# A change to a kernel

A Trainium2 kernel in raw Bass. Each change is traced through the code before it is run; then its result is given, and at the end why.

## The inputs

The reference program's inputs, by name, type and shape:

~~~text
x: float32 [32, 64, 256]
ctx_1024: float32 [32, 64, 128]
fside_BxSx2_0: float32 [32, 64, 2]
L0_xattn_Wq: float32 [256, 256]
L0_xattn_Wkv: float32 [128, 512]
L0_xattn_Wout: float32 [256, 256]
L0_xattn_bout: float32 [256]
L0_ffn_gamma: float32 [256]
L0_ffn_beta: float32 [256]
L0_ffn_mu: float32 [256, 16, 128]
L0_ffn_scale: float32 [1]
L0_ffn_W1: float32 [16, 256, 64]
L0_ffn_b1: float32 [16, 64]
L0_ffn_W2: float32 [16, 64, 256]
L0_ffn_b2: float32 [16, 256]
~~~

## The kernel

This version passes the check below. Parts that the changes do not touch are left out, as marked.

~~~python
import concourse.bass as bass
from concourse import mybir
from contextlib import ExitStack
F32 = mybir.dt.float32
F32R = mybir.dt.float32r
ALU = mybir.AluOpType
ACT = mybir.ActivationFunctionType
AX = mybir.AxisListType
P = 128
BATCH, SEQ, DIM, CDIM = 32, 64, 256, 128
TILES = BATCH * SEQ // P
KD = DIM // P
HEADS, HD = 32, 8
EXPERTS, SLOTS, HID = 16, 128, 64
ES = EXPERTS * SLOTS
AHEAD = 4
BANK = 512
LN_EPS = 1e-5
L2_EPS = 1e-12
ROPE_FREQ = (1.0, 0.01)
SAFE = 80.0
GROUPS = 4
HC = HID + 1
def wait(eng, sem, value):
    if isinstance(value, int) and value <= 0:
        return
    eng.wait_ge(sem, value)
def build(nc, x, ctx_in, pos, Wq, Wkv, Wout, bout, gamma, beta, mu, scale, W1, b1, W2, b2, out):
    ctx = ExitStack()
    with ctx:
        def sb(name, *shape, dt=F32):
            return ctx.enter_context(nc.sbuf_tensor(name, list(shape), dt))
        def split(name, *shape):
            return sb(name + "_h", *shape, dt=F32R), sb(name + "_l", *shape, dt=F32R)
        def sem(name):
            return ctx.enter_context(nc.semaphore(name))
# ... lines 37 to 72 left out
        vb = sb("vb", P, 2, 2, 2, 272)
        mx = sb("mx", P, GROUPS, 8)
        pb = sb("pb", P, 2, GROUPS, 8, SEQ)
        pT = sb("pT", P, 16, P)
        rc = sb("rc", P, DIM)
# ... lines 78 to 90 left out
        bank = [ctx.enter_context(nc.psum_tensor(f"bank{i}", [P, BANK], F32)) for i in range(8)]
# ... lines 92 to 142 left out
        k1_ready = sem("k1_ready")
# ... lines 144 to 197 left out
        def row(v, n):
            return v.rearrange("(a d) -> a d", a=1).broadcast_to([P, n])
        PER = BANK // (2 * HC)
        HG = [range(i, min(i + PER, EXPERTS)) for i in range(0, EXPERTS, PER)]
        GG = [(HG[i][0], HG[min(i + 1, len(HG) - 1)][-1] + 1) for i in range(0, len(HG), 2)]
        NB = (6, 7, 5, 6)
        LB = (0, 1, 2, 5)
        HB = (4, 5, 3)
        def flat(t):
            return t[:].rearrange("p a b -> p (a b)")
# ... lines 208 to 217 left out
        XW = EXPERTS * 2 * HC
# ... lines 219 to 226 left out
            def load_ctx(t, p):
                wait(sp, xT_filled, t - 1)
                sp.dma_start(ctile[:, p, :], ctx_d[:, t, :]).then_inc(ctx_loaded[p], 16)
            def store(t, p):
                sp.wait_ge(yo_ready, t + 1)
                sp.dma_start(out_d[:, t, :], yo[:, p, :]).then_inc(stored[p], 16)
# ... lines 233 to 267 left out
        def _(pool):
# ... lines 269 to 276 left out
            pool.wait_ge(consts_pool, 4)
            def rsqrt(a, r, tmp, step, base):
                n = r.shape[1]
                g.tensor_tensor(tmp[0], a, mhalf[:, 0:n], ALU.pow).then_inc(step, 1)
                g.tensor_tensor(tmp[2], a, mhalf[:, 0:n], ALU.mult).then_inc(step, 1)
                pool.wait_ge(step, base + 1)
                g.tensor_tensor(tmp[1], tmp[0], tmp[0], ALU.mult).then_inc(step, 1)
                pool.wait_ge(step, base + 3)
                g.tensor_tensor(tmp[1], tmp[1], tmp[2], ALU.mult).then_inc(step, 1)
                pool.wait_ge(step, base + 4)
                g.tensor_tensor(tmp[1], tmp[1], threehalf[:, 0:n], ALU.add).then_inc(step, 1)
                pool.wait_ge(step, base + 5)
                return g.tensor_tensor(r, tmp[0], tmp[1], ALU.mult)
            def norm_x(t, p):
                g.tensor_tensor(xc[:, p, :], xa[:, t, :], ln1[:, 4, t].unsqueeze(1).broadcast_to([P, DIM]),
                                ALU.subtract).then_inc(xc_done, 1)
                pool.wait_ge(xc_done, t + 1)
                wait(pool, xT_filled, t - 1)
                g.tensor_tensor(xn[:, p, :], xc[:, p, :], ln1[:, 6, t].unsqueeze(1).broadcast_to([P, DIM]),
                                ALU.mult).then_inc(xn_ready, 1)
                g.tensor_tensor(xa[:, t, :], xa[:, t, :], boutb[:], ALU.add).then_inc(xb_ready, 1)
            def deviations(L, t0, t1, step, base, done):
                rsqrt(L[:, 5, t0:t1], L[:, 6, t0:t1], (L[:, 1, t0:t1], L[:, 3, t0:t1], L[:, 7, t0:t1]), step, base)\
                    .then_inc(done, 1)
            def split_pool(raw, halves, base, done):
                high, low = halves
                g.tensor_copy(high, raw).then_inc(split_step, 1)
                pool.wait_ge(split_step, base + 1)
                g.tensor_tensor(low, raw, high.bitcast(F32), ALU.subtract).then_inc(done, 1)
            pool.wait_ge(var1_ready, 1)
            deviations(ln1, 0, AHEAD, r1_step, 0, r1_ready)
            pool.wait_ge(small_loaded, 32)
            pool.wait_ge(r1_ready, 1)
            for t in range(AHEAD):
                norm_x(t, t % 2)
            pool.wait_ge(var1_ready, 2)
            deviations(ln1, AHEAD, TILES, r1_step, 5, r1_ready)
            pool.wait_ge(r1_ready, 2)
            pool.wait_ge(mu_loaded, 16)
            for k in range(KD):
                g.tensor_tensor(musq[k], mu_raw[:, k, :], mu_raw[:, k, :], ALU.mult).then_inc(musq_ready, 1)
            pool.wait_ge(musq_ready, 2)
            g.tensor_tensor(musq[0], musq[0], musq[1], ALU.add).then_inc(musq_ready, 1)
            with pool.Fori(2, 5) as i:
                for p in range(2):
                    norm_x(i * 2 + p, p)
            pool.wait_ge(muss_clamped, 1)
            R = [mu_r[:, i, :] for i in range(5)]
            rsqrt(R[0], R[1], (R[2], R[3], R[4]), mur_step, 0).then_inc(mur_ready, 1)
            pool.wait_ge(mur_ready, 1)
            g.tensor_tensor(diag, ident[:].unsqueeze(1).broadcast_to([P, EXPERTS, P]),
                            R[1].unsqueeze(2).broadcast_to([P, EXPERTS, P]), ALU.mult).then_inc(diag_ready, 1)
            pool.wait_ge(rb_ready, 4)
            for k in range(KD):
                with pool.Fori(5 + k, 6 + k) as i:
                    for p in range(2):
                        norm_x(i * 2 + p, p)
                g.tensor_tensor(mu_raw[:, k, :], mu_raw[:, k, :], mu_rb, ALU.mult).then_inc(muscale_step, 1)
                pool.wait_ge(muscale_step, k + 1)
                split_pool(mu_raw[:, k, :], [h[:, k, :] for h in mun], k, mu_ready)
            with pool.Fori(7, TILES // 2) as i:
                for p in range(2):
                    norm_x(i * 2 + p, p)
            pool.wait_ge(w12_loaded, 48)
            split_pool(w1_raw, [flat(h) for h in w1], 2, w12_ready)
            split_pool(w2_raw, [flat(h) for h in w2], 3, w12_ready)
            pool.wait_ge(w12_ready, 2)
            g.memset(w12f[:, 0:XW], 0.0).then_inc(xw_step, 1)
            pool.wait_ge(xw_step, 1)
            for b in range(2):
                g.memset(xw[64 * b:64 * b + 64, :, b * HC + HID:b * HC + HC], 1.0).then_inc(xw_const, 1)
            pool.wait_ge(xw_const, 2)
            pool.wait_ge(var_ready, 1)
            deviations(ln2, 0, TILES - 4, r2_step, 0, r2_ready)
            def affine(t, p):
                pool.wait_ge(z_ready, t + 1)
                g.tensor_tensor(xl[:, p, :], xl[:, p, :], gammab, ALU.mult).then_inc(aff_step, 1)
                pool.wait_ge(aff_step, t + 1)
                g.tensor_tensor(xl[:, p, :], xl[:, p, :], betab, ALU.add).then_inc(xl_ready, 1)
            def row_scale(t, p):
                s = sm2[:, p, :]
                pool.wait_ge(ss_clamped, t + 1)
                rsqrt(s[:, 0:1], s[:, 3:4], (s[:, 1:2], s[:, 2:3], s[:, 4:5]), rn_step, t * 6).then_inc(rn_step, 1)
                pool.wait_ge(rn_step, t * 6 + 6)
                wait(pool, e_ready, (t - 1) * 4)
                g.tensor_tensor(rn[:, p:p + 1], s[:, 3:4], scaleb[:], ALU.mult).then_inc(rn_ready, 1)
            pool.wait_ge(wb_loaded, 64)
            affine(0, 0)
            row_scale(0, 0)
            affine(1, 1)
            for t in range(2):
                row_scale(t + 1, 1 - t)
                affine(t + 2, t)
                if t == 0:
                    pool.wait_ge(var_ready, 2)
                    deviations(ln2, TILES - 4, TILES, r2_step, 5, r2_ready)
            with pool.Fori(1, TILES // 2 - 1) as i:
                for p in range(2):
                    row_scale(i * 2 + p + 1, 1 - p)
                    affine(i * 2 + p + 2, p)
            row_scale(TILES - 1, 1)
        @block.scalar
        def _(act):
            a = nc.scalar
            act.wait_ge(ang_ready, 1)
            a.activation(ang[:], ang[:], ACT.Sin).then_inc(sin_ready, 1)
            act.wait_ge(wqkv_loaded, 32)
            a.copy(flat(wqkv[0]), flat(wqkv_raw)).then_inc(wqkv_step, 1)
            def exp_group(t, p, gr):
                act.wait_ge(sub_done, t * 4 + gr + 1)
                a.activation(pb[:, p, gr], pb[:, p, gr], ACT.Exp, scale=HD ** -0.5).then_inc(p_ready, 1)
            def pT_copy(t, gr):
                act.wait_ge(pT_filled, t * 4 + gr + 1)
                a.copy(pT[:, 4 * gr:4 * gr + 4, :].rearrange("p a b -> p (a b)"), bank[6 + gr % 2][:])\
                    .then_inc(pT_ready, 1)
            def v_copy(t, p):
                act.wait_ge(v_filled, t + 1)
                wait(act, o_filled, t - 1)
                for b in range(2):
                    for j in range(2):
                        src = bank[6][64 * b:64 * b + 64, 0:DIM].rearrange(
                            "p (m r j d) -> p r m j d", m=8, r=2, j=2)[:, :, :, j, :]
                        dst = vb[64 * j:64 * j + 64, p, b, :, 0:256].rearrange(
                            "p r (m c) -> p r m c", c=32)[:, :, :, 8 * j:8 * j + 8]
                        a.copy(dst, src).then_inc(v_ready, 1)
            def q_copy(t):
                act.wait_ge(kq_filled, t * 2 + 2)
                a.copy(qT[:], bank[3][:, 0:DIM].rearrange("p (j n) -> p j n", j=2)).then_inc(q_ready, 1)
            def k1_copy(t):
                for j in range(4):
                    a.activation(kT[:, 1, j, :], bank[3][:, DIM:DIM + P], ACT.Copy, scale=hmask[:, j:j + 1])\
                        .then_inc(k1_ready, 1)
            def xT_high(t):
                act.wait_ge(xT_filled, t + 1)
                a.copy(flat(xT[0]), bank[7][:, 0:3 * P]).then_inc(xT_split, 1)
            def step(s, p, before=True, after=True, ahead=True):
                for g0 in (0, 2):
                    if before:
                        for gr in (g0, g0 + 1):
                            pT_copy(s - 1, gr)
                    for gr in (g0, g0 + 1):
                        exp_group(s, p, gr)
                if after:
                    v_copy(s + 1, 1 - p)
                    q_copy(s + 1)
                    if ahead:
                        xT_high(s + 2)
                    k1_copy(s + 1)
            act.wait_ge(consts_dve, 4)
            xT_high(0)
            v_copy(0, 0)
            xT_high(1)
            act.wait_ge(hmask_step, 2)
            q_copy(0)
            k1_copy(0)
            step(0, 0, before=False)
            step(1, 1)
            with act.Fori(1, 4) as i:
                for p in range(2):
                    step(i * 2 + p, p)
            for c in range(4):
                act.wait_ge(rb_filled, c + 1)
                a.copy(mu_rb[:, c * BANK:(c + 1) * BANK], bank[NB[c]][:]).then_inc(rb_ready, 1)
            with act.Fori(4, TILES // 2 - 1) as i:
                for p in range(2):
                    step(i * 2 + p, p)
            step(TILES - 2, 0, ahead=False)
            step(TILES - 1, 1, after=False, ahead=False)
            def sumsq(t, p):
                act.wait_ge(xl_ready, t + 1)
                a.activation(sq, xl[:, p, :], ACT.Square, accum_out=ss[:, p:p + 1]).then_inc(ss_ready, 1)
            def slot_exps(t, p):
                act.wait_ge(rn_ready, t + 1)
                wait(act, es_ready, t)
                for c in range(4):
                    act.wait_ge(l_filled, t * 4 + c + 1)
                    a.activation(eb[:, 4 * c:4 * c + 4, :].rearrange("p a b -> p (a b)"), bank[LB[c]][:], ACT.Exp,
                                 scale=rn[:, p:p + 1], bias=nshift[:]).then_inc(e_ready, 1)
            def eT_copy(t, groups):
                for gr in groups:
                    act.wait_ge(eT_filled, t * 4 + gr + 1)
                    a.copy(eT[:, 4 * gr:4 * gr + 4, :].rearrange("p a b -> p (a b)"),
                           bank[(6, 7, 0, 1)[gr]][:]).then_inc(eT_act, 1)
            def gelus(t):
                for i, (e0, e1) in enumerate(GG):
                    act.wait_ge(hn_ready, t * len(HG) + min(2 * i + 2, len(HG)))
                    a.activation(hb[:, e0:e1], hb[:, e0:e1], ACT.Gelu).then_inc(h_ready, 1)
            def gT_high(t):
                for c in range(2):
                    act.wait_ge(g_filled, t * 2 + c + 1)
                    a.copy(gT[0][:, 4 * c:4 * c + 4, :].rearrange("p a b -> p (a b)"), bank[(6, 3)[c]][:])\
                        .then_inc(gT_split, 1)
            def ffn_step(s, p, last=False, sums=True):
                eT_copy(s, range(4) if last else (0, 2))
                gelus(s)
                if not last:
                    slot_exps(s + 1, 1 - p)
                gT_high(s)
                if sums:
                    sumsq(s + 2, p)
            act.wait_ge(shift_ready, 1)
            act.wait_ge(w12_ready, 2)
            sumsq(0, 0)
            for gr in range(2):
                pT_copy(TILES - 1, gr)
            slot_exps(0, 0)
            for gr in range(2, 4):
                pT_copy(TILES - 1, gr)
            sumsq(1, 1)
            with act.Fori(0, TILES // 2 - 1) as i:
                for p in range(2):
                    ffn_step(i * 2 + p, p)
            ffn_step(TILES - 2, 0, sums=False)
            ffn_step(TILES - 1, 1, last=True, sums=False)
        @block.vector
        def _(dve):
            v = nc.vector
            v.memset(vb[:].rearrange("p a b c d -> p (a b c d)"), 0.0).then_inc(consts_dve, 1)
            v.memset(hone[:].rearrange("p a b -> p (a b)"), 0.0).then_inc(consts_dve, 1)
            dve.wait_ge(consts_dve, 2)
            for b in range(2):
                hv = hone[64 * b:64 * b + 64].rearrange("p r (q j d) -> p r q j d", q=2, j=2)
                for r in range(2):
                    m = v.memset(hv[:, r, r, b, :], 1.0)
                m.then_inc(consts_dve, 1)
            def moments(st, L, t0, t1, var_scale, var_bias, step, base, done):
                L = [L[:, i, t0:t1] for i in range(8)]
                st = [st[:, t0:t1, i] for i in range(6)]
                v.tensor_tensor(L[0], st[1], st[4], ALU.add).then_inc(step, 1)
                v.tensor_tensor(L[1], st[1], st[4], ALU.subtract).then_inc(step, 1)
                v.tensor_tensor(L[2], st[2], st[5], ALU.add).then_inc(step, 1)
                dve.wait_ge(step, base + 3)
                v.tensor_scalar(L[4], L[0], 0.5, None, ALU.mult).then_inc(step, 1)
                v.tensor_tensor(L[3], L[1], L[1], ALU.mult).then_inc(step, 1)
                dve.wait_ge(step, base + 5)
                v.tensor_scalar(L[3], L[3], DIM / 4.0, None, ALU.mult).then_inc(step, 1)
                dve.wait_ge(step, base + 6)
                v.tensor_tensor(L[2], L[2], L[3], ALU.add).then_inc(step, 1)
                dve.wait_ge(step, base + 7)
                v.tensor_scalar(L[5], L[2], var_scale / DIM, var_bias, ALU.mult, ALU.add).then_inc(done, 1)
            dve.wait_ge(x_loaded[0], 16)
            for t in range(AHEAD):
                v.bn_stats(st1[:, t, :], xa[:, t, :]).then_inc(st1_ready, 1)
            dve.wait_ge(st1_ready, AHEAD)
            moments(st1, ln1, 0, AHEAD, 1.0, LN_EPS, var1_step, 0, var1_ready)
            PI = 3.141592653589793
            PI32 = 3.1415925
            TURN_HI, ROUND = 6.28125, 12582912.0
            TURN_LO = 2 * PI - TURN_HI
            dve.wait_ge(pos_loaded, 16)
            for f in range(2):
                v.tensor_scalar(ang[:, 1, :, :, f], posb[:], ROPE_FREQ[f], None, ALU.mult).then_inc(ang_step, 1)
            dve.wait_ge(ang_step, 2)
            v.tensor_scalar(ang[:, 0], ang[:, 1], PI / 2, None, ALU.add).then_inc(ang_step, 1)
            dve.wait_ge(ang_step, 3)
            v.tensor_scalar(turns[:], ang[:], 1 / (2 * PI), ROUND, ALU.mult, ALU.add).then_inc(ang_step, 1)
            dve.wait_ge(ang_step, 4)
            v.tensor_scalar(turns[:], turns[:], ROUND, None, ALU.subtract).then_inc(ang_step, 1)
            dve.wait_ge(ang_step, 5)
            af, tf = (z[:].rearrange("p a t c f -> p (a t c f)") for z in (ang, turns))
            v.scalar_tensor_tensor(out=af, in0=tf, scalar=-TURN_HI, in1=af, op0=ALU.mult, op1=ALU.add)\
                .then_inc(ang_step, 1)
            dve.wait_ge(ang_step, 6)
            v.scalar_tensor_tensor(out=af, in0=tf, scalar=-TURN_LO, in1=af, op0=ALU.mult, op1=ALU.add)\
                .then_inc(ang_step, 1)
            dve.wait_ge(ang_step, 7)
            v.tensor_scalar(af, af, PI32, -PI32, ALU.min, ALU.max).then_inc(ang_ready, 1)
            def xT_low(t):
                dve.wait_ge(xT_split, t + 1)
                v.tensor_tensor(flat(xT[1]), bank[7][:, 0:3 * P], flat(xT[0]).bitcast(F32), ALU.subtract)\
                    .then_inc(xT_ready, 1)
            def rope_products(t):
                dve.wait_ge(qk_filled, t + 1)
                src = bank[4][:].rearrange("p (h c) -> p h c", c=8)
                v.tensor_tensor(ra[:], src, cosb[:, t, :].unsqueeze(1).broadcast_to([P, 64, 8]), ALU.mult)\
                    .then_inc(ropeab_done, 1)
                v.tensor_tensor(rb[:], src, sinb[:, t, :].unsqueeze(1).broadcast_to([P, 64, 8]), ALU.mult)\
                    .then_inc(ropeab_done, 1)
            def rope_sums(t):
                wait(dve, kq_filled, t * 2)
                dve.wait_ge(ropeab_done, t * 2 + 2)
                for e in range(2):
                    v.tensor_tensor(qkr[:].rearrange("p a (n e) -> p (a n) e", e=2)[:, :, e],
                                    ra[:].rearrange("p h (c e) -> p (h c) e", e=2)[:, :, e],
                                    rb[:].rearrange("p h (c e) -> p (h c) e", e=2)[:, :, 1 - e],
                                    ALU.add).then_inc(qk_roped, 1)
            def k0_copy(t):
                dve.wait_ge(kq_filled, t * 2 + 1)
                v.tensor_tensor(kT[:, 0], bank[2][:, 0:P].unsqueeze(1).broadcast_to([P, 4, P]),
                                hmask[:].unsqueeze(2).broadcast_to([P, 4, P]), ALU.mult).then_inc(k0_ready, 1)
            def softmax_max(t, gr):
                dve.wait_ge(s_filled, t * 4 + gr + 1)
                v.reduce_max(mx[:, gr, :], bank[gr][:].rearrange("p (h k) -> p h k", k=SEQ), AX.X)\
                    .then_inc(max_done, 1)
            def softmax_sub(t, p, gr):
                dve.wait_ge(max_done, t * 4 + gr + 1)
                v.tensor_tensor(pb[:, p, gr], bank[gr][:].rearrange("p (h k) -> p h k", k=SEQ),
                                mx[:, gr, :].unsqueeze(2).broadcast_to([P, 8, SEQ]), ALU.subtract)\
                    .then_inc(sub_done, 1)
            def softmax(t, p, g0):
                for gr in (g0, g0 + 1):
                    softmax_max(t, gr)
                for gr in (g0, g0 + 1):
                    softmax_sub(t, p, gr)
            def normalise(t):
                dve.wait_ge(o_filled, t + 1)
                v.reciprocal(rc[:], bank[4][:, DIM:2 * DIM]).then_inc(rc_done, 1)
                dve.wait_ge(rc_done, t + 1)
                v.tensor_tensor(oT[:], bank[4][:, 0:DIM], rc[:], ALU.mult).then_inc(oT_ready, 1)
            def residual(t, b=5):
                dve.wait_ge(a_filled, t + 1)
                dve.wait_ge(xb_ready, t + 1)
                v.tensor_tensor(xa[:, t, :], bank[b][:, 0:DIM], xa[:, t, :], ALU.add).then_inc(x1_ready, 1)
                dve.wait_ge(x1_ready, t + 1)
                v.bn_stats(st2[:, t, :], xa[:, t, :]).then_inc(st2_ready, 1)
            def step(s, p, before=True, after=True, out=True, ahead=True, norms=False):
                softmax(s, p, 0)
                if after:
                    rope_products(s + 1)
                if norms:
                    dve.wait_ge(muss_ready, 1)
                    v.tensor_scalar(mu_r[:, 0, :], bank[5][:, DIM:DIM + EXPERTS], L2_EPS * L2_EPS, None, ALU.max)\
                        .then_inc(muss_clamped, 1)
                softmax(s, p, 2)
                if after:
                    rope_sums(s + 1)
                if out:
                    residual(s - 2)
                if after:
                    k0_copy(s + 1)
                if ahead:
                    xT_low(s + 2)
                if before:
                    normalise(s - 1)
# ... lines 611 to 656 left out
            step(6, 0, norms=True)
            step(7, 1)
            with dve.Fori(4, TILES // 2 - 1) as i:
                for p in range(2):
                    step(i * 2 + p, p)
            dve.wait_ge(st2_ready, TILES - 4)
            moments(st2, ln2, 0, TILES - 4, 1 + LN_EPS, LN_EPS * LN_EPS, var_step, 0, var_ready)
            step(TILES - 2, 0, ahead=False)
            def center(t, p):
                wait(dve, xlT_filled, t - 1)
                v.tensor_scalar(xl[:, p, :], xa[:, t, :], ln2[:, 4, t].unsqueeze(1), ln2[:, 6, t].unsqueeze(1),
                                ALU.subtract, ALU.mult).then_inc(z_ready, 1)
            def clamp(t, p):
                dve.wait_ge(ss_ready, t + 1)
                wait(dve, rn_ready, t - 1)
                v.tensor_scalar(sm2[:, p, 0:1], ss[:, p:p + 1], L2_EPS * L2_EPS, None, ALU.max)\
                    .then_inc(ss_clamped, 1)
            def xlT_copy(t):
                dve.wait_ge(xlT_filled, t + 1)
                v.tensor_copy(flat(xlT[0]), bank[2][:, 0:DIM]).then_inc(xlT_split, 1)
                dve.wait_ge(xlT_split, t + 1)
                v.tensor_tensor(flat(xlT[1]), bank[2][:, 0:DIM], flat(xlT[0]).bitcast(F32), ALU.subtract)\
                    .then_inc(xlT_ready, 1)
            def xw_copy(t):
                for c in range(2):
                    dve.wait_ge(xw_filled, t * 2 + c + 1)
                    for b in range(2):
                        rows = slice(64 * b, 64 * b + 64)
                        v.tensor_tensor(xw[rows, 8 * c:8 * c + 8, b * HC:b * HC + HID],
                                        bank[2 + c][rows].rearrange("p (e h) -> p e h", h=HID),
                                        b1b[rows, 8 * c:8 * c + 8, :], ALU.add).then_inc(xw_ready, 1)
            def eT_copy(t, gr):
                dve.wait_ge(eT_filled, t * 4 + gr + 1)
                v.tensor_copy(eT[:, 4 * gr:4 * gr + 4, :].rearrange("p a b -> p (a b)"), bank[(6, 7, 0, 1)[gr]][:])\
                    .then_inc(eT_dve, 1)
            def sums(t, p):
                wait(dve, esT_filled, t)
                dve.wait_ge(e_ready, t * 4 + 4)
                v.reduce_sum(es[:], eb[:], AX.X).then_inc(es_ready, 1)
                dve.wait_ge(es_ready, t + 1)
                v.reduce_sum(rs[:, p, 0:1], es[:], AX.X).then_inc(rs_step, 1)
                dve.wait_ge(rs_step, t * 2 + 1)
                v.reciprocal(rs[:, p, 1:2], rs[:, p, 0:1]).then_inc(rs_step, 1)
            def hidden(t, last):
                for i, gr in enumerate(HG):
                    if i == 3 and not last:
                        eT_copy(t, 3)
                    n, e0 = len(gr), gr[0]
                    dve.wait_ge(h_filled, t * len(HG) + i + 1)
                    src = bank[HB[i % 3]][:, 0:n * 2 * HC].rearrange("p (n b c) -> p n b c", b=2, c=HC)
                    v.reciprocal(rh[:, e0:e0 + n, :], src[:, :, :, HID]).then_inc(rh_done, 1)
                    dve.wait_ge(rh_done, t * len(HG) + i + 1)
                    v.tensor_tensor(hb[:, e0:e0 + n], src[:, :, :, 0:HID],
                                    rh[:, e0:e0 + n, :].unsqueeze(3).broadcast_to([P, n, 2, HID]),
                                    ALU.mult).then_inc(hn_ready, 1)
            def gT_low(t):
                dve.wait_ge(esT_filled, t + 1)
                v.tensor_copy(esT[:], bank[7][0:EXPERTS, 0:P]).then_inc(esT_ready, 1)
                for c in range(2):
                    high, low = (h[:, 4 * c:4 * c + 4, :].rearrange("p a b -> p (a b)") for h in gT)
                    dve.wait_ge(gT_split, t * 2 + c + 1)
                    v.tensor_tensor(low, bank[(6, 3)[c]][:], high.bitcast(F32), ALU.subtract).then_inc(gT_ready, 1)
            def finish(t, p):
                dve.wait_ge(y_filled, t + 1)
                dve.wait_ge(rs_step, t * 2 + 2)
                if not isinstance(t, int) or t >= 2:
                    dve.wait_ge(stored[p], (t - p) * 8)
                v.scalar_tensor_tensor(out=yo[:, p, :], in0=bank[4][:, 0:DIM], scalar=rs[:, p, 1:2], in1=xa[:, t, :],
                                       op0=ALU.mult, op1=ALU.add).then_inc(yo_ready, 1)
            def ffn_step(s, p, last=False, ahead=True):
                if not last:
                    clamp(s + 1, 1 - p)
                xw_copy(s)
                if not last:
                    xlT_copy(s + 1)
                hidden(s, last)
                if not last:
                    eT_copy(s, 1)
                if ahead:
                    center(s + 2, p)
                gT_low(s)
                if not last:
                    sums(s + 1, 1 - p)
                finish(s, p)
            dve.wait_ge(r2_ready, 1)
            center(0, 0)
            center(1, 1)
            softmax(TILES - 1, 1, 0)
            softmax(TILES - 1, 1, 2)
            residual(TILES - 3)
            xlT_copy(0)
            clamp(0, 0)
            normalise(TILES - 2)
            residual(TILES - 2, 3)
            dve.wait_ge(wb_loaded, 64)
            dve.wait_ge(xw_const, 2)
            sums(0, 0)
            normalise(TILES - 1)
            residual(TILES - 1)
            ffn_step(0, 0)
            dve.wait_ge(st2_ready, TILES)
            moments(st2, ln2, TILES - 4, TILES, 1 + LN_EPS, LN_EPS * LN_EPS, var_step, 7, var_ready)
            ffn_step(1, 1)
            dve.wait_ge(r2_ready, 2)
            with dve.Fori(1, TILES // 2 - 1) as i:
                for p in range(2):
                    ffn_step(i * 2 + p, p)
            ffn_step(TILES - 2, 0, ahead=False)
            ffn_step(TILES - 1, 1, last=True, ahead=False)
        @block.tensor
        def _(pe):
            mm = nc.tensor.matmul
            pe.wait_ge(consts_pool, 4)
            def mm3(o, a, b, first=True, last=True):
                mm(o, a[1], b[0], start=first, stop=False)
                mm(o, a[0], b[1], start=False, stop=False)
                return mm(o, a[0], b[0], start=False, stop=last)
            def transpose_x(t, p):
                pe.wait_ge(xn_ready, t + 1)
                pe.wait_ge(ctx_loaded[p], (t - p) * 8 + 16)
                wait(pe, xT_ready, t)
                wait(pe, pT_ready, (t - 2) * 4)
                for k in range(KD):
                    nc.tensor.transpose(bank[7][:, k * P:(k + 1) * P], xn[:, p, k * P:(k + 1) * P], ident[:])
                nc.tensor.transpose(bank[7][:, 2 * P:3 * P], ctile[:, p, :], ident[:]).then_inc(xT_filled, 1)
            def project_qk(t):
                pe.wait_ge(xT_ready, t + 1)
                wait(pe, oT_ready, t - 2)
                for k in range(KD):
                    mm3(bank[4][:, 0:DIM], [h[:, k, :] for h in xT], [h[:, k, :] for h in wqkv],
                        first=(k == 0), last=(k == KD - 1))
                mm3(bank[4][:, DIM:2 * DIM], [h[:, KD, :] for h in xT], [h[:, KD, :] for h in wqkv])\
                    .then_inc(qk_filled, 1)
            def project_v(t):
                wait(pe, v_ready, t * 4)
                wait(pe, pT_ready, (t - 1) * 4)
                mm3(bank[6][:, 0:DIM], [h[:, KD, :] for h in xT], [h[:, KD + 1, :] for h in wqkv])\
                    .then_inc(v_filled, 1)
            def transpose_kq(t):
                pe.wait_ge(qk_roped, t * 2 + 2)
                wait(pe, sub_done, t * 4)
                nc.tensor.transpose(bank[2][:, 0:P], qkr[:, 1, 0:P], ident[:]).then_inc(kq_filled, 1)
                for k in range(KD):
                    nc.tensor.transpose(bank[3][:, k * P:(k + 1) * P], qkr[:, 0, k * P:(k + 1) * P], ident[:])
                nc.tensor.transpose(bank[3][:, DIM:DIM + P], qkr[:, 1, P:2 * P], ident[:]).then_inc(kq_filled, 1)
            def logits(t, g0, half):
                if half:
                    pe.wait_ge(k1_ready, t * 4 + 4)
                else:
                    pe.wait_ge(q_ready, t + 1)
                    pe.wait_ge(k0_ready, t + 1)
                for b in range(2):
                    for g in (g0, g0 + 1):
                        rows, cols = slice(32 * g, 32 * g + 32), slice(64 * b, 64 * b + 64)
                        m = mm(bank[g][cols, 256 * half:256 * half + 256].rearrange("p (j n) -> p j n", j=4),
                               qT[rows, half, cols], kT[rows, half, :, cols], start=True, stop=True)
                        if half and b:
                            m.then_inc(s_filled, 1)
            def transpose_p(t, p, gr, more=True):
                pe.wait_ge(p_ready, t * 4 + gr + 1)
                if gr == 0:
                    wait(pe, v_ready, t * 4 + 8 if more else TILES * 4)
                if gr == 1 and more:
                    pe.wait_ge(xT_ready, t + 3)
                if gr >= 2:
                    pe.wait_ge(pT_ready, t * 4 + gr - 1)
                for i in range(4):
                    m = nc.tensor.transpose(bank[6 + gr % 2][:, i * P:(i + 1) * P],
                                            pb[:, p, gr, 2 * i:2 * i + 2, :].rearrange("p h k -> p (h k)"),
                                            ident[:])
                m.then_inc(pT_filled, 1)
            def attend(t, p, roped=True):
                pe.wait_ge(pT_ready, t * 4 + 4)
                pe.wait_ge(v_ready, t * 4 + 4)
                if roped:
                    pe.wait_ge(ropeab_done, t * 2 + 6)
                else:
                    pe.wait_ge(oT_ready, t)
                def product(half, r, g, lhs, cols, c):
                    return mm(bank[4][32 * g:32 * g + 32, c:c + cols.stop - cols.start], lhs,
                              pT[:, 4 * g + 2 * half + r, cols], start=(r == 0), stop=(r == 1))
                for half in range(2):
                    for b in range(2):
                        for r in range(2):
                            for g in range(GROUPS):
                                c = 256 * r + 32 * (half * GROUPS + g)
                                product(half, r, g, vb[:, p, b].rearrange("p r c -> p (r c)")[:, c:c + 32],
                                        slice(64 * b, 64 * b + 64), half * P + b * 64)
                    for r in range(2):
                        for g in range(GROUPS):
                            m = product(half, r, g, hone[:, r, :], slice(0, P), DIM + half * P)
                m.then_inc(o_filled, 1)
            def project_out(t, k, b=5):
                if k == 0:
                    pe.wait_ge(oT_ready, t + 1)
                    wait(pe, x1_ready, t)
                m = mm(bank[b][:, 0:DIM], oT[:, k * P:(k + 1) * P], wo[:, k, :], start=(k == 0), stop=(k == KD - 1))
                if k == KD - 1:
                    m.then_inc(a_filled, 1)
            def mu_sums(s, q):
                pe.wait_ge(musq_ready, 3)
                pe.wait_ge(x1_ready, s - 2)
                for e in range(4 * q, 4 * q + 4):
                    m = mm(bank[5][:, DIM + e:DIM + e + 1], musq[0][:, e * SLOTS:(e + 1) * SLOTS], ones[:, 0:1],
                           start=True, stop=True)
                if q == 3:
                    m.then_inc(muss_ready, 1)
            def step(s, p, before=True, after=True, out=True, ahead=True, norms=None):
                if before:
                    transpose_p(s - 1, 1 - p, 0, more=after)
                logits(s, 0, 0)
                if before:
                    transpose_p(s - 1, 1 - p, 1, more=after)
                logits(s, 0, 1)
                if before:
                    transpose_p(s - 1, 1 - p, 2)
                if after and before:
                    project_qk(s + 1)
                logits(s, 2, 0)
                if norms is not None:
                    mu_sums(s, norms)
                if before:
                    transpose_p(s - 1, 1 - p, 3)
                logits(s, 2, 1)
                if norms == 3:
                    pe.wait_ge(muss_clamped, 1)
                if out:
                    for k in range(KD):
                        project_out(s - 2, k)
                if after:
                    project_v(s + 1)
                    if before:
                        attend(s - 1, 1 - p)
                    transpose_kq(s + 1)
                    if ahead:
                        transpose_x(s + 2, p)
            transpose_x(0, 0)
            pe.wait_ge(wqkv_ready, 1)
            project_qk(0)
            project_v(0)
            transpose_x(1, 1)
            transpose_kq(0)
            project_qk(1)
            step(0, 0, before=False, out=False)
            step(1, 1, out=False)
            pe.wait_ge(wo_loaded, 16)
            step(2, 0)
            for q in range(4):
                step(3 + q, (3 + q) % 2, norms=q)
            step(7, 1)
            pe.wait_ge(diag_ready, 1)
            pe.wait_ge(v_ready, 36)
            pe.wait_ge(xT_ready, 10)
            for c in range(4):
                if c == 2:
                    pe.wait_ge(x1_ready, 6)
                if c == 3:
                    pe.wait_ge(rb_ready, 1)
                mm(bank[NB[c]][:], ones[:], diag[:, 4 * c:4 * c + 4, :].rearrange("p e s -> p (e s)"),
                   start=True, stop=True).then_inc(rb_filled, 1)
            pe.wait_ge(rb_ready, 4)
            with pe.Fori(4, TILES // 2 - 1) as i:
                for p in range(2):
                    step(i * 2 + p, p)
            step(TILES - 2, 0, ahead=False)
            def transpose_xl(t, p):
                pe.wait_ge(xl_ready, t + 1)
                wait(pe, xw_ready, t * 4 - 2)
                for k in range(KD):
                    m = nc.tensor.transpose(bank[2][:, k * P:(k + 1) * P], xl[:, p, k * P:(k + 1) * P], ident[:])
                m.then_inc(xlT_filled, 1)
            def slot_logits(t):
                pe.wait_ge(xlT_ready, t + 1)
                for c in range(4):
                    if c < 2:
                        wait(pe, (eT_act, eT_dve)[c], (t * 2, t * 2 - 1)[c])
                    elif c == 3:
                        wait(pe, hn_ready, (t - 1) * len(HG) + 5)
                    for k in range(KD):
                        m = mm3(bank[LB[c]][:], [h[:, k, :] for h in xlT],
                                [h[:, k, c * BANK:(c + 1) * BANK] for h in mun], first=(k == 0), last=(k == KD - 1))
                    m.then_inc(l_filled, 1)
            def expand(t):
                pe.wait_ge(e_ready, t * 4 + 3)
                for c in range(2):
                    for k in range(KD):
                        m = mm3(bank[2 + c][:], [h[:, k, :] for h in xlT],
                                [h[:, k, c * BANK:(c + 1) * BANK] for h in w1], first=(k == 0), last=(k == KD - 1))
                    m.then_inc(xw_filled, 1)
            def transpose_e(t):
                for gr in range(4):
                    pe.wait_ge(e_ready, t * 4 + gr + 1)
                    for i in range(4):
                        m = nc.tensor.transpose(bank[(6, 7, 0, 1)[gr]][:, i * P:(i + 1) * P], eb[:, 4 * gr + i, :],
                                                ident[:])
                    m.then_inc(eT_filled, 1)
            def dispatch(t):
                pe.wait_ge(xw_ready, t * 4 + 4)
                for i, gr in enumerate(HG):
                    if i == 0:
                        wait(pe, yo_ready, t)
                    if i >= 3:
                        pe.wait_ge(hn_ready, t * len(HG) + i - 2)
                    for n, e in enumerate(gr):
                        m = mm(bank[HB[i % 3]][:, n * 2 * HC:(n + 1) * 2 * HC], eb[:, e, :], xw[:, e, :],
                               start=True, stop=True)
                    m.then_inc(h_filled, 1)
            def combine(t, last):
                pe.wait_ge(es_ready, t + 1)
                pe.wait_ge(eT_act, t * 2 + (4 if last else 2))
                pe.wait_ge(eT_dve, t * 2 + (0 if last else 2))
                nc.tensor.transpose(bank[7][0:EXPERTS, 0:P], es[:], ident[:]).then_inc(esT_filled, 1)
                for c in range(2):
                    pe.wait_ge(h_ready, t * len(GG) + c + 2)
                    for i in range(4):
                        for b in range(2):
                            for r in range(2):
                                e = 8 * c + 2 * i + r
                                m = mm((bank[6], bank[3])[c][64 * r:64 * r + 64, i * P + b * 64:i * P + b * 64 + 64],
                                       hb[:, e, b, :], eT[:, e, b * 64:b * 64 + 64], start=True, stop=True)
                    m.then_inc(g_filled, 1)
            def contract(t):
                pe.wait_ge(esT_ready, t + 1)
                mm(bank[4][:, 0:DIM], esT[:], b2s[:], start=True, stop=False)
                for i in range(EXPERTS // 2):
                    pe.wait_ge(gT_ready, t * 2 + i // 4 + 1)
                    m = mm3(bank[4][:, 0:DIM], [h[:, i, :] for h in gT], [h[:, i, :] for h in w2],
                            first=False, last=(i == EXPERTS // 2 - 1))
                m.then_inc(y_filled, 1)
            def ffn_step(s, p, last=False, expanded=False):
                if not expanded:
                    expand(s)
                transpose_e(s)
                if expanded:
                    pe.wait_ge(x1_ready, TILES)
                if not last:
                    transpose_xl(s + 1, 1 - p)
                dispatch(s)
                if not last:
                    slot_logits(s + 1)
                combine(s, last)
                contract(s)
            step(TILES - 1, 1, after=False, ahead=False)
            attend(TILES - 2, 0, roped=False)
            pe.wait_ge(sub_done, TILES * 4)
            transpose_xl(0, 0)
            for gr in range(2):
                transpose_p(TILES - 1, 1, gr, more=False)
            pe.wait_ge(x1_ready, TILES - 2)
            pe.wait_ge(mu_ready, 2)
            slot_logits(0)
            for gr in range(2, 4):
                transpose_p(TILES - 1, 1, gr, more=False)
            for k in range(KD):
                project_out(TILES - 2, k, 3)
            attend(TILES - 1, 1, roped=False)
            pe.wait_ge(x1_ready, TILES - 1)
            pe.wait_ge(w12_ready, 2)
            expand(0)
            pe.wait_ge(wb_loaded, 64)
            pe.wait_ge(e_ready, 4)
            for k in range(KD):
                project_out(TILES - 1, k)
            ffn_step(0, 0, expanded=True)
            ffn_step(1, 1)
            with pe.Fori(1, TILES // 2 - 1) as i:
                for p in range(2):
                    ffn_step(i * 2 + p, p)
            ffn_step(TILES - 2, 0)
            ffn_step(TILES - 1, 1, last=True)
_INS = ['x', 'ctx_1024', 'fside_BxSx2_0', 'L0_xattn_Wq', 'L0_xattn_Wkv', 'L0_xattn_Wout', 'L0_xattn_bout',
        'L0_ffn_gamma', 'L0_ffn_beta', 'L0_ffn_mu', 'L0_ffn_scale', 'L0_ffn_W1', 'L0_ffn_b1', 'L0_ffn_W2',
        'L0_ffn_b2']
def kernel(**inputs):
# ... lines 1031 to 1036 left out
    for name in _INS:
        a = _np.ascontiguousarray(inputs[name])
        arrays[f"in_{name}"] = a
        args.append(nc.dram_tensor(f"in_{name}", a.shape, _mybir.dt.from_np(a.dtype), kind="ExternalInput").ap())
    out = nc.dram_tensor("out", (BATCH, SEQ, DIM), F32, kind="ExternalOutput").ap()
# ... lines 1042 to 1045 left out
~~~

## The check

Each version is built for the chip and then run in the instruction-level simulator with its race detector on. The run must end, and the outputs must be finite and agree with the reference within bounds. A version can fail by a data race, a semaphore race, a deadlock, NaN or inf, wrong values, a read of memory that it has not written, or a refusal by the build. The simulator fills memory that was never written with NaN and refuses most reads of bytes that still belong to an earlier tile.

## Change 1, to the kernel above

~~~diff
--- before.py
+++ after.py
@@ -799,14 +799,14 @@
                 for k in range(KD):
                     nc.tensor.transpose(bank[3][:, k * P:(k + 1) * P], qkr[:, 0, k * P:(k + 1) * P], ident[:])
                 nc.tensor.transpose(bank[3][:, DIM:DIM + P], qkr[:, 1, P:2 * P], ident[:]).then_inc(kq_filled, 1)
-            def logits(t, g0, half):
+            def logits(t, half):
                 if half:
                     pe.wait_ge(k1_ready, t * 4 + 4)
                 else:
                     pe.wait_ge(q_ready, t + 1)
                     pe.wait_ge(k0_ready, t + 1)
                 for b in range(2):
-                    for g in (g0, g0 + 1):
+                    for g in range(GROUPS):
                         rows, cols = slice(32 * g, 32 * g + 32), slice(64 * b, 64 * b + 64)
                         m = mm(bank[g][cols, 256 * half:256 * half + 256].rearrange("p (j n) -> p j n", j=4),
                                qT[rows, half, cols], kT[rows, half, :, cols], start=True, stop=True)
@@ -864,20 +864,18 @@
             def step(s, p, before=True, after=True, out=True, ahead=True, norms=None):
                 if before:
                     transpose_p(s - 1, 1 - p, 0, more=after)
-                logits(s, 0, 0)
+                logits(s, 0)
                 if before:
                     transpose_p(s - 1, 1 - p, 1, more=after)
-                logits(s, 0, 1)
+                logits(s, 1)
                 if before:
                     transpose_p(s - 1, 1 - p, 2)
                 if after and before:
                     project_qk(s + 1)
-                logits(s, 2, 0)
                 if norms is not None:
                     mu_sums(s, norms)
                 if before:
                     transpose_p(s - 1, 1 - p, 3)
-                logits(s, 2, 1)
                 if norms == 3:
                     pe.wait_ge(muss_clamped, 1)
                 if out:
~~~

### Trace

1. The hunks, in order.
   - Hunk 1: `logits(t, g0, half)` becomes `logits(t, half)`. Its loop covers `range(GROUPS)`, so one call writes banks 0 to 3. Half 0 writes columns 0:256 and half 1 writes 256:512. Semaphores: `q_ready`, `k0_ready`, `k1_ready`, `s_filled`.
   - Hunk 2: in PE `step`, `logits(s, 0)` and `logits(s, 1)` replace the two early calls. The calls `logits(s, 2, 0)` and `logits(s, 2, 1)`, which stood after `project_qk` and after `transpose_p` 3, are gone.

2. Waits that moved. Previously the first write of banks 2 and 3 came from `logits(s, 2, 0)`. It stood behind `logits(s, 0, 1)`, whose first line is `pe.wait_ge(k1_ready, t * 4 + 4)`. Now half 0 of banks 2 and 3 stands behind only `pe.wait_ge(q_ready, t + 1)` and `pe.wait_ge(k0_ready, t + 1)`. The `k1_ready` wait comes later, in `logits(s, 1)`.

3. `s_filled` counts. For half 1, b = 1, the increments come for g = 0, 1, 2, 3, four per tile. `softmax_max(t, gr)` waits `t * 4 + gr + 1`. At t = 0 the values 1 to 4 mean banks 0 to 3; at t = 8, 33 to 36; at t = 15, 61 to 64. Matmuls complete in program order, so each value covers both halves of its bank. The counts hold.

4. Are banks 0 to 3 free of the previous tile's logits? `transpose_kq(t)` has `wait(pe, sub_done, t * 4)`, and it precedes `logits(t, 0)` on PE. For t = 8 that is 32, all eight tiles subtracted. Closed for the softmax reads on DVE.

5. Bank 2 also holds K, columns 0:128, read by `k0_copy` from `bank[2][:, 0:P]`. That copy increments `k0_ready` once per tile, and half 0 waits t + 1 before any matmul. Closed by that wait.

6. Bank 3 holds Q in 0:256 and the second K block in 256:384. There are two readers, both on ScalarE: `q_copy` reads `bank[3][:, 0:DIM]` and increments `q_ready`. `k1_copy` reads `bank[3][:, DIM:DIM + P]` four times and increments `k1_ready` four times. Is `k1_copy` finished before the half 0 write of bank 3?
   - Tile 0: ACT issues `q_copy(0)`, then `k1_copy(0)`. `q_ready` reaches 1 while the four K copies are still to run. On PE, `logits(0, 0)` needs `q_ready` 1 and `k0_ready` 1, neither of which says anything about `k1_copy`.
   - Tile 8: ACT step 7 ends `v_copy(8)`, `q_copy(8)`, `xT_high(9)`, `k1_copy(8)`. PE step 8 runs `transpose_p(7, 1, 0)`, waiting `p_ready` 29 and `v_ready` 36; both precede `k1_copy(8)` on ACT. Then `logits(8, 0)` waits `q_ready` 9 and `k0_ready` 9. `k1_ready` 36 is not required.
   - Tile 15: the same, `q_ready` 16 only, with `k1_copy(15)` reading afterwards; there `ahead=False` leaves no `xT_high` between the two copies.

7. Does another chain order them? `k0_copy` on DVE waits only `kq_filled` t * 2 + 1. `transpose_p` 0 waits `p_ready` and `v_ready`, earlier ACT work. `transpose_p` 1, with its `xT_ready` wait, follows `logits(s, 0)`, and `xT_ready` depends on `xT_high`, which precedes `k1_copy` anyway. Nothing closes it. DVE's lines 611 to 656 are left out, but a DVE instruction there cannot order this pair unless PE waits for it, and PE's printed waits name only these semaphores.

8. Is the overlap a fault when the columns are disjoint? The write takes `bank[3][cols, 0:256]`, the read takes 256:384 on all partitions: different bytes, same bank, same quadrants (b = 0 touches partitions 0 to 63, b = 1 touches 64 to 127). The Trainium skill's PSUM page says that a TensorE write and a ScalarE read in one bank and quadrant collide even at disjoint columns, raise an error and damage the read. It asks for semaphore guards by bank and quadrant. So this is a bank conflict that no semaphore orders.

9. Bytes of the K block: half 0 does not write 256:384, and half 1 is behind `k1_ready`. No stale value would follow in a byte-level model, so wrong numbers are not the first sign.

10. Deadlock? `logits(s, 1)` waits `k1_ready` s * 4 + 4 before `transpose_p` 2, exactly where the old `logits(s, 0, 1)` waited. ACT reaches `k1_copy(s)` at the end of its step s - 1 (tile 0 in the prologue), needing only PE work of earlier steps. No new cycle. Every group's matmul uses `start=True, stop=True`, so cleared bits disturb no open sum.

11. Weighed: the counts, bank reuse and liveness hold. The one fault is PE writing bank 3 while `k1_copy` may still read it, unordered from tile 0 on. The forecast is a PSUM bank conflict reported by the race detector.

Verdict before the run: it fails with a data race (chance of passing: 6 in 100).

### Result

The version failed with a data race.

~~~text
PsumBankConflict: PSUM bank conflict (core 0): PE WRITE(bank3) and the earlier Activation READ(bank3) both use PSUM bank 3, partitions 0-31, and nothing orders them: the earlier instruction is Activation instruction #13 and engine PE is only synchronized with Activation instructions through #9.
Prior Instruction I-553 : ACT Activation out=[dt.float32@kT_set+896:[[1024, 128], [1, 128]]] in=[dt.float32@bank3_set+256:[[512, 128], [1, 128]], 0, dt.float32@hmask_set+3:[[4, 128], [1, 1]], 0] func=ActivationFunctionType.Copy  update:S[k1_ready]++1
Current Instruction I-2324 :  PE Matmult out=[dt.float32@bank3_set:[[512, 64], [1, 256]]] in=[dt.float32@kT_set+98304:[[1024, 32], [128, 4], [1, 64]], dt.float32@qT_set+24576:[[256, 32], [1, 64]]] start_tensor_calc=True stop_tensor_calc=True tile_size=(32, 64) tile_position=(96, 0) 
~~~

## Trying a fix

Step 6 found this: Activation #13, the k1_copy read at bank3_set+256 with hmask_set+3 and k1_ready, is unordered before PE's half 0 write at bank3_set, tile_position=(96, 0). PE is synchronized only through #9. Half 0 must wait k1_ready before that write.

~~~diff
--- before.py
+++ after.py
@@ -806,4 +806,5 @@
                     pe.wait_ge(q_ready, t + 1)
                     pe.wait_ge(k0_ready, t + 1)
+                    pe.wait_ge(k1_ready, t * 4 + 4)
                 for b in range(2):
                     for g in range(GROUPS):
~~~

The count t * 4 + 4 covers all four k1_copy reads of the tile before any logits matmul touches bank 3, in every iteration. ScalarE reaches them with PE work that precedes logits(t, 0), including transpose_x(t + 1), so no waiting cycle appears. The earlier wait only advances an existing one. Bank 2 stays guarded by k0_ready and s_filled counts are unchanged. A second, hidden bank conflict is the remaining risk and looks small. Chance of passing: 95 in 100.

The patched version passed the check.

The run confirms that the order closes the fault and ends without deadlock in the simulator; it was not run on a chip. The wait also holds half 0 of banks 0 to 2, giving up their overlap with `k1_copy`; it could stand before the first bank 3 matmul. Half 1's wait is now redundant. "including transpose_x(t + 1)" fails at tile 15, and "must wait k1_ready" names one way: `k1_copy` before `q_copy` would serve too, if the `kq_filled` wait, which now stands only in `q_copy`, is moved ahead of both.

## Why change 1 failed

The deciding rule is on the Trainium skill's PSUM page: accesses of two engines to PSUM must be kept apart by bank and quadrant, not by address.

Before the change, groups 2 and 3 started only behind `logits(s, 0, 1)`, so its `k1_ready` wait protected bank 3 through PE's program order.

A chip could be harmed too, if the two accesses overlap in time, which was not run.

The trace in hindsight. The forecast of the change was right, by the real cause. Steps 6 and 8 decided it. Steps 6, 7 and 11 go too far for tile 8. Before step 8, PE runs `pe.wait_ge(rb_ready, 4)`, and ACT counts `rb_ready` in the `mu_rb` copies, which follow `k1_copy(8)` at the end of its step 7, so `k1_copy(8)` is ordered before `logits(8, 0)`. Step 7's "Nothing closes it" is therefore false for that tile, and so is its claim that PE's printed waits name only the listed semaphores; the missing order stands at tiles 0 and 15. Recounted and holding: `s_filled` 33 to 36 and 61 to 64, `sub_done` 32, `p_ready` 29, `v_ready` 36, `k1_ready` 36. Step 7's argument about the left-out DVE lines is too short: a wait on `k1_ready` there, before `k0_copy(0)`, would have ordered the pair through `k0_ready`, which PE does wait for. The message shows that nothing of the kind orders tile 0, and those lines run before `step(6, 0, norms=True)`, so they cannot wait for `k1_copy(15)`. The patched version's run bears out step 10: even with the wait on `k1_ready` earlier on PE there is no deadlock in the simulator.

To carry over. When matmuls into several PSUM banks are regrouped ahead of a wait, list for each bank and quadrant every other engine that may still access any column of it, and check that the first write there, not only a later one, is ordered behind the last such access, by a wait of its own or through another chain.
